# A change to a kernel

A Trainium2 kernel in raw Bass. Each change is traced through the code before it is run; then its result is given, and at the end why.

## The inputs

From the reference program:

~~~python
kernel_name = 'mk_gnn_resnorm_d2_gnn_r32_81ebd7'
~~~

The reference program's inputs, by name, type and shape:

~~~text
x: float32 [3125, 256]
src: int32 [53125]
dst: int32 [53125]
edge_attr_64: float32 [53125, 64]
edge_weight: float32 [53125]
L0_gnn_W1: float32 [256, 256]
L0_gnn_b1: float32 [256]
L0_gnn_W2: float32 [256, 256]
L0_gnn_b2: float32 [256]
L1_gnn_eps: float32 []
L1_gnn_ee_w1: float32 [64, 256]
L1_gnn_ee_b1: float32 [256]
L1_gnn_ee_w2: float32 [256, 256]
L1_gnn_ee_b2: float32 [256]
L1_gnn_w1: float32 [256, 1024]
L1_gnn_b1: float32 [1024]
L1_gnn_g1: float32 [1024]
L1_gnn_be1: float32 [1024]
L1_gnn_w2: float32 [1024, 1024]
L1_gnn_b2: float32 [1024]
L1_gnn_g2: float32 [1024]
L1_gnn_be2: float32 [1024]
L1_gnn_w3: float32 [1024, 256]
L1_gnn_b3: float32 [256]
L1_gnn_bn_g: float32 [256]
L1_gnn_bn_b: float32 [256]
~~~

## The kernel

This version passes the check below. Parts that the changes do not touch are left out, as marked.

~~~python
from contextlib import ExitStack
import concourse.bass as bass
from concourse import mybir
F32 = mybir.dt.float32
F32R = mybir.dt.float32r
I32 = mybir.dt.int32
ALU = mybir.AluOpType
ACT = mybir.ActivationFunctionType
AX_X = mybir.AxisListType.X
N, E, D, ED, H = 3125, 53125, 256, 64, 1024
P = 128
BLOCKS = -(-N // P)
TILES = E // N
LAST_ROWS = N - (BLOCKS - 1) * P
LAST_TILES = -(-E // P) - (BLOCKS - 1) * TILES
ROWS_PADDED = BLOCKS * P
EDGES_PADDED = BLOCKS * TILES * P
EDGES = [1, 4]
# ... lines 19 to 25 stand in the diff
AHEAD = 4
ENDING = 3
CHUNKS = [(0, 6), (6, 6), (12, 5)]
KD = D // 128
KH = H // 128
ROWS, LOW = 33, 32
LN_EPS = 1e-5
NORM_EPS = 1e-12
SLOPE = 0.2
SUMS = 10
def wait(eng, sem, value):
    if isinstance(value, int) and value <= 0:
        return
    eng.wait_ge(sem, value)
# ... lines 40 to 42 left out
        self.edge = edge
        self.steps = [(-1, TILES - edge, edge), (0, 0, 4)] + [(0, j, m) for j, m in PAIRS[2:]] + [(1, 0, edge)]
        self.slot = [0]
        for _, _, m in self.steps:
# ... lines 47 to 66 left out
OH_SLOTS = TILES + 2 * EDGES[-1]
OH_GROUPS = [(0, 0), (1, 1), (2, 3), (4, 5), (6, 8), (9, 9)]
# ... lines 69 to 83 left out
        ins = dve.tensor_scalar(out_[:, i, :], lanes, which[:, i:i + 1], None, ALU.is_equal)
# ... lines 85 to 90 left out
    first = 1 if isinstance(b, int) and b == 0 else 0
    last = LAST_PAIRS if is_last(b) else SUMS
# ... lines 93 to 101 left out
def block_at(p):
    return BLOCKS - 1 if isinstance(p, int) and p == 0 else p - 1
def sum_steps_at(p):
    first = 1 if isinstance(p, int) and p == 1 else 0
    last = LAST_PAIRS if isinstance(p, int) and p == 0 else SUMS
# ... lines 107 to 113 left out
def gnn_program(nc, x, xT, src, dst, weight, attrT, w1T, w2T, bias01, bias02, eps_in, ee_w1, ee_b1row, ee_b1,
# ... lines 115 to 118 left out
    table_dram = nc.dram_tensor("table_dram", (ROWS_PADDED + 1, 2 * D), F32).ap()
    with ExitStack() as keep:
        def sb(name, shape, dt, ctx=keep):
            return ctx.enter_context(nc.sbuf_tensor(name, shape, dt))
        def psum(name, shape, ctx):
            return ctx.enter_context(nc.psum_tensor(name, shape, F32))
        def sem(name, ctx=keep):
            return ctx.enter_context(nc.semaphore(name))
        dst_f = sb("dst_f", [P, BLOCKS, TILES], F32)
        rel = sb("rel", [P, BLOCKS, TILES], F32)
        lane = sb("lane", [P, 3 * P], F32)
# ... lines 130 to 139 stand in the diff
        with ExitStack() as ca:
            def sa(name, shape, dt):
                return sb(name, shape, dt, ca)
            def ma(name):
                return sem(name)
            oh = sb("oh", [P, OH_SLOTS, P], F32R)
# ... lines 146 to 150 left out
            attr = sa("attr", [ED + 1, TILES * P], F32)
            raw_base = nc.sbuf_base
# ... lines 153 to 161 stand in the diff
            holds = sa("holds", [1, len(EDGES)], F32)
            ones_c = sa("ones_c", [P, 1], F32)
# ... lines 164 to 170 stand in the diff
            b0_sum = sa("b0_sum", [ROWS, D], F32)
# ... lines 172 to 227 left out
            dd_end = [ma(f"dd_end{n}") for n in range(ENDING)]
            da_end = [ma(f"da_end{n}") for n in range(ENDING)]
            x1_stored, hb_stored = ma("x1_stored"), ma("hb_stored")
# ... lines 231 to 237 stand in the diff
            N_CONST = 16 * 14
# ... lines 239 to 252 left out
            def one(k):
                return bass.ds(k, 1)
            def piece(ap, k, m):
# ... lines 256 to 261 stand in the diff
            def m2(name):
                return sem(name)
            def place(address):
                assert nc.sbuf_base <= address
                if nc.sbuf_base < address:
                    s2(f"unused{address}", [P, (address - nc.sbuf_base) // 4], F32)
                assert nc.sbuf_base == address
            assert nc.sbuf_base == weights_base
            w1_low = s2("w1_low", [128, KD, H], F32R)
            w2_low = s2("w2_low", [128, KH, H], F32R)
# ... lines 272 to 300 stand in the diff
            bs = [s2(f"bs{n}", [P, 2, 6], F32) for n in range(2)]
            mv = [s2(f"mv{n}", [P, 8], F32) for n in range(2)]
# ... lines 303 to 347 left out
            pieces = [(w1_raw[:, k, :], w1_high[:, k, :], w1_low[:, k, :]) for k in range(KD)]
# ... lines 349 to 373 stand in the diff
                    return (a2, a1)[layer]
                return (a1, a2)[layer]
# ... lines 376 to 379 left out
        def _(sp):
# ... lines 381 to 506 left out
            with sp.If(lvl > 0):
# ... lines 508 to 514 stand in the diff
                    load_near_attr(1, c)
                weights = [(load_w2, k) for k in range(KH)] + [(load_w1, k) for k in range(KD)]
# ... lines 517 to 534 left out
                load_xr(BLOCKS - 2)
# ... lines 536 to 541 stand in the diff
                store_hb(BLOCKS - 2, 1)
                store_hb(BLOCKS - 1, 0)
                second_near()
            with sp.Else():
                sp.wait_ge(prep, 3)
                sp.dma_start(table_dram[ZERO_ROW:ZERO_ROW + 1, :].rearrange("r (k n) -> (r k) n", n=P),
                             zero_oh[0:2 * D // P, :]).then_inc(zero_stored, 16)
# ... lines 549 to 571 left out
        def _(pool):
# ... lines 573 to 629 left out
            def second_stage():
# ... lines 631 to 645 left out
                def row_gather(path, p, b, j):
                    if path.row_free(p, j // 2) > 0:
                        pool.wait_ge(sum_done, path.row_free(p, j // 2))
                        pool.nop(nofuse=True)
                    pool.indirect_dma_start(
                        out=grow[:, j, :].bitcast(F32), out_offset=None, in_=table_dram,
# ... lines 652 to 699 stand in the diff
                        row_gather(path, BLOCKS, last, j)
                def general_program():
                    pool.wait_ge(zero_stored, 16)
                    pool.wait_ge(table_stored, 16 * BLOCKS)
                    pool.wait_ge(edge_dense, BLOCKS)
# ... lines 705 to 718 left out
        def _(pe):
# ... lines 720 to 739 left out
            def near_step(path, b, c, bank):
# ... lines 741 to 754 left out
                mm.then_inc(summed, near_inc(b, c))
            def turn(b):
                pe.wait_ge(s_ready, b + 1)
                wait(pe, sT_ready, b)
# ... lines 759 to 765 stand in the diff
                        pe.wait_ge(consts, N_CONST)
# ... lines 767 to 772 stand in the diff
                elif part < 2 * KD:
                    if k == 0:
                        pe.wait_ge(sT_ready, b + 1)
                    mm = pe.matmul(ps_d[:, 0:D], sT[:, k * P:(k + 1) * P], w2T_sb[:, k, :], start=False,
                                   stop=(k == KD - 1))
                    if k == KD - 1:
                        mm.then_inc(dense, 1)
                else:
                    if k == 0 and edge_bank(b) is ps_w:
                        after(pe, dd_of, b - 1, HB_MADE)
# ... lines 783 to 794 stand in the diff
                        edge_layer(q, k)
# ... lines 796 to 805 stand in the diff
                    near_step(path, b, SUMS - 1, bank)
# ... lines 807 to 832 left out
            def general_program():
# ... lines 834 to 837 left out
                def general_block(b):
# ... lines 839 to 843 left out
                    with pe.Fori(0, BLOCKS) as n:
                        q = b * BLOCKS + n
                        for k, (j0, m) in enumerate(PAIRS):
# ... lines 847 to 851 left out
                            mm.then_inc(summed, 1)
                    turn(b)
                    for part in range(3 * KD):
                        products(b, part)
                general_block(0)
# ... lines 857 to 885 stand in the diff
                    pe.wait_ge(prep2, 3)
                    for bank in [ps_z[layer][:, n, :] for layer in range(2) for n in range(2)] + [ps_y[:, :]]:
                        for half in range(2):
                            mm = pe.matmul(bank[:, half * D:(half + 1) * D], zero2[:, :], zrow[:, :], start=half == 0,
                                           stop=half == 1, skip_group_check=True)
                    mm.then_inc(banks_written, 1)
                def add_tile(j, slot, start, stop):
                    return pe.matmul(ps_s[:, :], oh[:, slot, :], grow[:, j, :], start=start, stop=stop,
                                     skip_group_check=True)
                def first_step(path, c):
                    _, j0, m = path.steps[c]
                    for j in range(j0, j0 + m):
                        pe.wait_ge(got[j], 16)
# ... lines 899 to 906 stand in the diff
                        mm.then_inc(sum_done, 1)
                    else:
                        mm.then_inc(sum_done, SUMS - LAST_PAIRS)
# ... lines 910 to 931 left out
                def layer1(b, n):
                    if n == 0:
                        pe.wait_ge(hT_ready, b + 1)
                    pe.wait_ge(z_open[0][n], b + 1)
                    cols = slice(n * 512, (n + 1) * 512)
                    for k in range(KD):
                        mm = three(ps_z[0][:, n, :], [hT[:, a, k * P:(k + 1) * P] for a in range(2)],
                                   [w[:, k, cols] for w in (w1_high, w1_low)], k == KD - 1)
                    mm.then_inc(z_done[0], 1)
# ... lines 941 to 975 left out
                def turn_z(path, layer, b, half, free=None):
# ... lines 977 to 990 left out
                    mm.then_inc(turned2[layer], 1)
                def is_late(i):
                    return isinstance(i, int) and 0 < i <= LATE
                def sums(path, p, first, end):
                    for c in sum_steps_at(p):
# ... lines 996 to 1032 stand in the diff
                        sums(path, i, LATE_SUM, SUMS)
# ... lines 1034 to 1142 left out
        def _(act):
# ... lines 1144 to 1148 left out
            def weight_highs(first, end):
                for whole, high_part, _ in pieces[first:end]:
                    act.activation(high_part, whole, ACT.Copy).then_inc(w_high, 1)
# ... lines 1152 to 1170 left out
            def norm(b):
                made, at = da_of(b)
                after(act, dd_of, b, 1)
                act.activation(sq[:, :], o[:, :], ACT.Square, accum_out=st[:, 0:1]).then_inc(made, 1)
                act.wait_ge(made, at + 2)
                act.activation(st[:, 1:2], st[:, 0:1], ACT.Sqrt).then_inc(made, 1)
            def deviation(b):
                after(act, dd_of, b, 6)
                act.activation(st[:, 5:6], st[:, 4:5], ACT.Sqrt, bias=ln_eps[:, :]).then_inc(da_of(b)[0], 1)
# ... lines 1180 to 1186 stand in the diff
                        highs(path, q, q, k)
                    if exists(b - 2) and s == 0:
# ... lines 1189 to 1198 stand in the diff
                for k in range(LEAD):
                    highs(path, 0, 0, k)
                for b in range(BLOCKS - 2):
                    near_block(path, b, b % 2)
# ... lines 1203 to 1208 stand in the diff
                highs(path, last, last, 3)
# ... lines 1210 to 1212 left out
                act.wait_ge(w_in, 16 * (KD + KH + 2))
                act.wait_ge(edge_net, NP * last + LAST_PAIRS)
# ... lines 1215 to 1219 left out
                weight_highs(0, 1)
# ... lines 1221 to 1229 stand in the diff
                        for k in range(NP):
# ... lines 1231 to 1239 left out
            def second_stage():
# ... lines 1241 to 1245 left out
                def open_z(layer, b, n):
                    wait(act, zn_ready[layer][n], b)
                    at = layer * H + n * 512
                    act.activation(ps_z[layer][:, n, :], bias[:, at:at + 512], ACT.Copy)\
                       .then_inc(z_open[layer][n], 1)
# ... lines 1251 to 1253 left out
                def h_high(b):
                    act.wait_ge(h_turned, b + 1)
                    wait(act, z_done[0], 2 * b)
                    act.activation(hT[:, 0, :], ps_tr[:, 0, 0:KD * P], ACT.Copy).then_inc(hT_high, 1)
                def deviation(layer, b):
                    act.wait_ge(ln[layer], LN * b + 3)
                    act.activation(mv[layer][:, 2:3], mv[layer][:, 1:2], ACT.Sqrt, bias=ln_eps[:, :])\
                       .then_inc(std[layer], 1)
                def normalize(layer, b, free=None):
                    act.wait_ge(ln[layer], LN * (b + 1))
                    if free:
                        act.wait_ge(turned2[free[0]], 2 * (free[1] + 1))
                    elif layer == 0:
                        wait(act, turned2[1], 2 * b)
                    else:
                        act.wait_ge(turned2[0], 2 * (b + 1))
                    act.activation(zn[:, 0:512], z_of(layer, b)[:, 0, :], ACT.Identity,
                                   bias=mv[layer][:, 4:5], scale=mv[layer][:, 3:4]).then_inc(zn_ready[layer][0], 1)
# ... lines 1272 to 1355 left out
                def last_blocks():
# ... lines 1357 to 1374 left out
                    finish_std(LAST - 1, 1)
# ... lines 1376 to 1399 stand in the diff
                    for i in range(1, LATE + 1):
# ... lines 1401 to 1436 left out
        def _(dve):
# ... lines 1438 to 1573 left out
            def near_block(path, b, bank, places=range(NP)):
# ... lines 1575 to 1579 left out
                for s in places:
# ... lines 1581 to 1601 left out
                    if s == 6 and exists(b + 1):
# ... lines 1603 to 1608 stand in the diff
                    dve.wait_ge(high, k + 1)
# ... lines 1610 to 1612 left out
                near_oh(path, 0, 1)
# ... lines 1614 to 1620 stand in the diff
                near_block(path, before, 1, range(NP - 1))
# ... lines 1622 to 1671 left out
            def second_stage():
                def enter():
                    dve.memset(zero2[:, :], 0.0).then_inc(prep2, 1)
                    dve.memset(zrow[:, :], 0.0).then_inc(prep2, 1)
                    dve.tensor_copy(ident_r[:, :], ident[:, :]).then_inc(prep2, 1)
                def weight_lows(first, end):
                    for n in range(first, end):
# ... lines 1679 to 1687 stand in the diff
                dst2 = dst_f[:, :, :].rearrange("p b j -> p (b j)")
                def near_oh(path, p, group):
                    steps = [c for c in range(OH_GROUPS[group][0], OH_GROUPS[group][1] + 1) if c in sum_steps_at(p)]
                    if not steps:
                        return
                    wait(dve, sum_done, SUMS * (p - 1) + steps[-1] + 1)
                    span, j0, _ = path.steps[steps[0]]
                    m = sum(path.steps[c][2] for c in steps)
                    equal(dve, oh[:, path.slot[steps[0]]:path.slot[steps[0]] + m, :],
                          lane[:, (1 - span) * P:(2 - span) * P], rel2[:, tile_cols(block_at(p) + span, j0, m)], m)\
                        .then_inc(oh2_ready, sum(sum_inc_at(p, c) for c in steps))
                def take_h(b, steps, loaded):
                    dve.wait_ge(sum_done, steps)
# ... lines 1701 to 1706 stand in the diff
                    dve.wait_ge(h_half, loaded)
                    dve.tensor_tensor(h[:, :], ps_s[:, D:2 * D], h[:, :], ALU.add).then_inc(h_ready, 1)
# ... lines 1709 to 1726 left out
                def normalize(layer, b, free=None):
                    if free:
                        dve.wait_ge(turned2[free[0]], 2 * (free[1] + 1))
                    elif layer == 0:
                        wait(dve, turned2[1], 2 * b)
                    else:
                        dve.wait_ge(turned2[0], 2 * (b + 1))
                    m = mv[layer]
                    dve.tensor_scalar(zn[:, 512:H], z_of(layer, b)[:, 1, :], m[:, 0:1], m[:, 3:4], ALU.subtract,
                                      ALU.mult).then_inc(zn_ready[layer][1], 1)
# ... lines 1737 to 1864 left out
                def last_blocks():
# ... lines 1866 to 1894 left out
                    finish1(LAST)
# ... lines 1896 to 1922 stand in the diff
# ... lines 1923 to 2011 left out
~~~

## The check

Each version is built for the chip and then run in the instruction-level simulator with its race detector on. The run must end, and the outputs must be finite and agree with the reference within bounds. A version can fail by a data race, a semaphore race, a deadlock, NaN or inf, wrong values, a read of memory that it has not written, or a refusal by the build. The simulator fills memory that was never written with NaN and refuses most reads of bytes that still belong to an earlier tile.

## Change 1, to the kernel above

~~~diff
--- before.py
+++ after.py
@@ -19,7 +19,9 @@
 PAIRS = [(0, 2), (2, 2), (4, 2), (6, 2), (8, 2), (10, 2), (12, 2), (14, 2), (16, 1)]
 NP = len(PAIRS)
 LAST_PAIRS = LAST_TILES // 2
-ABSENT = (BLOCKS - 2) * P
+FIRST_COUNT = 2
+ABSENT_BLOCKS = 3
+ABSENT = (BLOCKS - ABSENT_BLOCKS) * P
 ZERO_ROW = ROWS_PADDED
 assert LAST_TILES % 2 == 0
 LEAD = 3
@@ -130,10 +132,8 @@
         level = sb("level", [1, 1], I32)
         src_all = sb("src_all", [P, BLOCKS * TILES], I32)
         ident = sb("ident", [P, P], F32)
-        early_src = sb("early_src", [P, LAST_TILES], F32)
-        early_far = sb("early_far", [P, LAST_TILES], F32)
-        early_gap = sb("early_gap", [P, LAST_TILES], F32)
-        early_idx = sb("early_idx", [P, LAST_TILES], I32)
+        early_src = sb("early_src", [P, TILES], F32)
+        early_idx = sb("early_idx", [P, TILES], I32)
         w_in = sem("w_in")
         eps_t = sb("eps_t", [P, 1], F32)
         ln_eps = sb("ln_eps", [P, 1], F32)
@@ -153,9 +153,20 @@
             raw = sa("raw", [P, TILES, D], F32)
             msg_base = nc.sbuf_base
             msg = sa("msg", [P, TILES, 2, 2 * D], F32R)
-            dst_i = sa("dst_i", [P, BLOCKS, TILES], I32)
-            base = sa("base", [P, BLOCKS * TILES], F32)
-            bad = sa("bad", [P, len(EDGES), BLOCKS, TILES], F32)
+            spare_base = nc.sbuf_base
+            with ExitStack() as ci:
+                dst_i = sb("dst_i", [P, BLOCKS, TILES], I32, ci)
+                base = sb("base", [P, BLOCKS * TILES], F32, ci)
+                bad = sb("bad", [P, len(EDGES), BLOCKS, TILES], F32, ci)
+                spare_end = nc.sbuf_base
+            assert nc.sbuf_base == spare_base
+            squares = sa("squares", [P, 3 * P], F32)
+            source_oh = sa("source_oh", [P, 3 * P], F32R)
+            target_oh = sa("target_oh", [P, P], F32R)
+            counts = [sa(f"counts{p}", [P, ABSENT_BLOCKS * P], F32R) for p in range(2)]
+            early_far, early_gap = sa("early_far", [P, TILES], F32), sa("early_gap", [P, TILES], F32)
+            if nc.sbuf_base < spare_end:
+                sa("spare", [P, (spare_end - nc.sbuf_base) // 4], F32)
             w_sb = sa("w_sb", [P, BLOCKS * TILES], F32)
             idx = [sa(f"idx{c}", [P, m], I32) for c, (_, m) in enumerate(CHUNKS)]
             bad_sum = sa("bad_sum", [P, len(EDGES)], F32)
@@ -164,7 +175,6 @@
             zero_oh = sa("zero_oh", [P, P], F32)
             b0_raw = sa("b0_raw", [ROWS, 2, D], F32)
             we1 = sa("we1", [ED + 1, D], F32)
-            early_end = nc.sbuf_base
             w1T_sb = sa("w1T_sb", [128, KD, D], F32)
             w2T_sb = sa("w2T_sb", [128, KD, D], F32)
             we2 = sa("we2", [128, KD, D], F32)
@@ -231,7 +241,9 @@
             table_stored = ma("table_stored")
             zero_made, zero_stored = ma("zero_made"), ma("zero_stored")
             early_ready, source_ready = ma("early_ready"), ma("source_ready")
+            target_ready, squared = ma("target_ready"), ma("squared")
             counted, counts_copied = ma("counted"), ma("counts_copied")
+            row_in, absent_added = ma("row_in"), ma("absent_added")
             DD = 11
             DA = 5
             X_READ, TABLE_MADE, HB_MADE = 4, 10, 11
@@ -256,6 +268,22 @@
                 return ap[bass.ds(k * m, m), :].rearrange("(k p) n -> p k n", p=128)
             def rows(ap, b):
                 return ap[bass.ds(b * P, P), :]
+            def early_tiles(path, p):
+                if p == 0:
+                    return [(BLOCKS - 1, j) for j in range(LAST_TILES)] + \
+                           [(BLOCKS - 2, j) for j in range(TILES - path.edge, TILES)]
+                return [(0, j) for j in range(LAST_TILES, TILES - path.edge)]
+            def early_column(path, b, j):
+                if b == 0:
+                    return j - LAST_TILES
+                return TILES - LAST_TILES - path.edge + b * TILES + j - ((BLOCKS - 1) * TILES - path.edge)
+            def counted_tile(path, n):
+                behind = early_tiles(path, 1)
+                if n < len(behind):
+                    return (1, n == 0, n == len(behind) - 1) + behind[n]
+                ahead = early_tiles(path, 0)
+                n -= len(behind)
+                return (0, n == 0, n == len(ahead) - 1) + ahead[n]
         with ExitStack() as cb:
             def s2(name, shape, dt):
                 return sb(name, shape, dt, cb)
@@ -272,29 +300,29 @@
             w3_low = s2("w3_low", [128, KH, D], F32R)
             w1_high = s2("w1_high", [128, KD, H], F32R)
             a1 = s2("a1", [128, 2, KH, P], F32R)
-            ident_r = s2("ident_r", [P, P], F32R)
+            zero2 = s2("zero2", [P, P], F32)
             place(raw_base + 8 * 4 * D)
             bias = s2("bias", [P, 2 * H + D], F32)
-            w3_high = s2("w3_high", [128, KH, D], F32R)
-            a2 = s2("a2", [128, 2, KH, P], F32R)
-            aF = [s2(f"aF{n}", [128, KH, P], F32) for n in range(2)]
-            zn = s2("zn", [P, H], F32)
+            place(msg_base)
+            w2_high = s2("w2_high", [128, KH, H], F32R)
+            place(msg_base + 8 * 16 * D)
+            grow = s2("grow", [P, TILES, 2 * D], F32R)
             hT = s2("hT", [128, 2, KD * P], F32R)
-            counts = hT[:, 1, :]
+            place(spare_base)
             bng, bnb = s2("bng", [P, D], F32), s2("bnb", [P, D], F32)
-            place(msg_base + 8 * 16 * D)
-            w2_high = s2("w2_high", [128, KH, H], F32R)
-            source_oh = w2_high[:, 3:5, :].rearrange("p a (j n) -> p (a j) n", n=2 * P)
-            place(msg_base + 16 * 16 * D)
-            assert nc.sbuf_base + LAST_TILES * 8 * D <= early_end
-            grow = s2("grow", [P, TILES, 2 * D], F32R)
-            zero2 = s2("zero2", [P, P], F32)
-            zrow = s2("zrow", [P, D], F32)
-            hbx = s2("hbx", [P, D], F32)
             x1f = s2("x1f", [P, D], F32)
-            h = s2("h", [P, D], F32)
+            ident_r = s2("ident_r", [P, P], F32R)
             t = s2("t", [P, D], F32)
             v = s2("v", [P, D], F32)
+            zrow = s2("zrow", [P, D], F32)
+            w3_high = s2("w3_high", [128, KH, D], F32R)
+            far_row = w3_high[:, 0:2, :].rearrange("p a d -> p (a d)")
+            aF1 = s2("aF1", [128, KH, P], F32)
+            a2 = s2("a2", [128, 2, KH, P], F32R)
+            aF = [s2("aF0", [128, KH, P], F32), aF1]
+            zn = s2("zn", [P, H], F32)
+            hbx = s2("hbx", [P, D], F32)
+            h = s2("h", [P, D], F32)
             g1, be1 = s2("g1", [128, KH], F32), s2("be1", [128, KH], F32)
             g2, be2 = s2("g2", [128, KH], F32), s2("be2", [128, KH], F32)
             idx2 = [s2(f"idx2_{c}", [P, m], I32) for c, (_, m) in enumerate(CHUNKS)]
@@ -349,25 +377,35 @@
             pieces += [(w2_raw[:, k, :], w2_high[:, k, :], w2_low[:, k, :]) for k in range(KH)]
             pieces += [tuple(w[:, k:k + KH // 2, :] for w in (w3_raw, w3_high, w3_low)) for k in (0, KH // 2)]
             N_SPLIT = len(pieces)
-            HALVES = 2 * N_SPLIT
             LAYER_1, LAYER_2 = 2 * KD, 2 * (KD + KH)
-            assert HALVES == LAYER_2 + 4
+            HALVES = LAYER_2 + 2
+            FIRST_HALVES = LAYER_1 + KH
+            def half_of(m):
+                if m < LAYER_1:
+                    return m // 2, m % 2
+                return KD + (m - LAYER_1) % KH, (m - LAYER_1) // KH
             def flat(part, half):
                 if len(part.shape) == 3:
                     part = part.rearrange("p a b -> p (a b)")
                 return part[:, half * 512:(half + 1) * 512]
             LAST = BLOCKS - 1
             def half_bank(m):
-                if m < 2:
-                    return ps_z[0][:, m, :]
+                if m < 4:
+                    return ps_z[m // 2][:, m % 2, :]
+                if m < 8:
+                    return (ps_y[:, :], ps_tr[:, 1, :], ps_z[1][:, 0, :], ps_z[1][:, 1, :])[m - 4]
                 if m < 14:
-                    return (ps_z[1][:, 0, :], ps_z[1][:, 1, :], ps_y[:, :], ps_tr[:, 1, :])[(m - 2) % 4]
+                    return (ps_y[:, :], ps_z[1][:, 1, :])[m % 2]
                 return (ps_y[:, :], ps_z[0][:, 0, :], ps_z[0][:, 1, :])[(m - 14) % 3]
             def half_bank_free(m):
                 if m < 6:
                     return 0
+                if m < 8:
+                    return m - 3
+                if m < 9:
+                    return 5
                 if m < 14:
-                    return m - 3
+                    return m - 1
                 return (13, 0, 0)[m - 14] if m < 17 else m - 2
             def a_of(layer, p):
                 if isinstance(p, int) and (layer, p) in ((0, LAST), (1, LAST - 1)):
@@ -508,7 +546,7 @@
                 load_xs(0)
                 load_xT(0)
                 sp.wait_ge(zero_made, 1)
-                for b in range(BLOCKS - 2, BLOCKS):
+                for b in range(BLOCKS - ABSENT_BLOCKS, BLOCKS):
                     sp.dma_start(rows(table_dram, b), s_r[:, :]).then_inc(zero_stored, 16)
                 sp.dma_start(table_dram[ZERO_ROW:ZERO_ROW + 1, :], s_r[0:1, :]).then_inc(zero_stored, 16)
                 for c in range(3):
@@ -536,6 +574,8 @@
                 load_xT(BLOCKS - 1)
                 store_table(BLOCKS - 3, 0)
                 load_xr(BLOCKS - 1)
+                sp.wait_ge(table_stored, 16 * (BLOCKS - 2))
+                sp.dma_start(far_row.bitcast(F32), rows(table_dram, BLOCKS - 3)).then_inc(row_in, 16)
                 store_hb(BLOCKS - 3, 0)
                 store_table(BLOCKS - 2, 1)
                 put_table(BLOCKS - 1, 0)
@@ -652,48 +692,31 @@
                         in_offset=bass.IndirectOffsetOnAxis(
                             ap=src_all[:, b * TILES + j:b * TILES + j + 1], axis=0),
                     ).then_inc(got[j], 16)
-                def early_sources(first):
-                    pool.tensor_copy(early_src[:, :], src_all[:, first:first + LAST_TILES]).then_inc(early_ready, 1)
-                    pool.wait_ge(early_ready, 1)
-                    pool.tensor_scalar(early_far[:, :], early_src[:, :], float(ABSENT), None, ALU.is_ge)\
-                        .then_inc(early_ready, 1)
-                    pool.tensor_scalar(early_gap[:, :], early_src[:, :], -1.0, float(ZERO_ROW), ALU.mult, ALU.add)\
-                        .then_inc(early_ready, 1)
-                    pool.wait_ge(early_ready, 3)
-                    pool.tensor_tensor(early_far[:, :], early_far[:, :], early_gap[:, :], ALU.mult)\
-                        .then_inc(early_ready, 1)
-                    pool.wait_ge(early_ready, 4)
-                    pool.tensor_tensor(early_far[:, :], early_far[:, :], early_src[:, :], ALU.add)\
-                        .then_inc(early_ready, 1)
-                    pool.wait_ge(early_ready, 5)
-                    pool.tensor_copy(early_idx[:, :], early_far[:, :]).then_inc(early_ready, 1)
-                    pool.tensor_scalar(early_src[:, :], early_src[:, :], float(-ABSENT), None, ALU.add)\
-                        .then_inc(early_ready, 1)
-                    pool.wait_ge(early_ready, 7)
-                    pool.wait_ge(summed, SUMS * LAST - 1)
-                    for j in range(LAST_TILES):
-                        ins = pool.tensor_scalar(source_oh[:, j, :], lane[:, P:3 * P], early_src[:, j:j + 1], None,
-                                                 ALU.is_equal)
-                    ins.then_inc(source_ready, 1)
-                def early_gathers():
-                    pool.wait_ge(s_ready, BLOCKS)
-                    pool.tensor_copy(ident_r[:, :], ident[:, :]).then_inc(prep2, 3)
-                    pool.wait_ge(zero_stored, 48)
-                    pool.wait_ge(table_stored, 16 * (BLOCKS - 2))
-                    for j in range(LAST_TILES):
+                def early_gathers(path, p):
+                    for b, j in early_tiles(path, p):
+                        if b == LAST:
+                            pool.wait_ge(summed, SUMS * (LAST - 1) + LAST_PAIRS + j // 4 + 1)
+                        elif b == LAST - 1:
+                            pool.wait_ge(summed, SUMS * LAST + 1)
+                        else:
+                            pool.wait_ge(summed, SUMS * (LAST - 1) + LAST_PAIRS + j // 4 + 1)
+                        pool.nop(nofuse=True)
+                        n = early_column(path, b, j)
                         pool.indirect_dma_start(
                             out=grow[:, j, :].bitcast(F32), out_offset=None, in_=table_dram,
-                            in_offset=bass.IndirectOffsetOnAxis(ap=early_idx[:, j:j + 1], axis=0),
+                            in_offset=bass.IndirectOffsetOnAxis(ap=early_idx[:, n:n + 1], axis=0),
                         ).then_inc(got[j], 16)
                 def near_program(path):
                     last = BLOCKS - 1
-                    early_sources(last * TILES)
-                    early_gathers()
+                    pool.wait_ge(early_ready, 6)
+                    pool.wait_ge(zero_stored, 16 * (ABSENT_BLOCKS + 1))
+                    pool.wait_ge(table_stored, 16 * (BLOCKS - ABSENT_BLOCKS))
+                    early_gathers(path, 0)
+                    early_gathers(path, 1)
                     pool.wait_ge(table_stored, 16 * BLOCKS)
-                    pool.wait_ge(edge_dense, BLOCKS)
-                    for j in range(TILES - path.edge, TILES):
-                        row_gather(path, 0, last - 1, j)
-                    for p in range(1, BLOCKS):
+                    for j in list(range(LAST_TILES)) + list(range(TILES - path.edge, TILES)):
+                        row_gather(path, 1, block_at(1), j)
+                    for p in range(2, BLOCKS):
                         for j in range(TILES):
                             row_gather(path, p, block_at(p), j)
                     for j in range(path.edge):
@@ -759,7 +782,14 @@
                 for n in range(4):
                     mm = pe.transpose(ps_t[:, n * P:(n + 1) * P], s_r[:, n * 128:(n + 1) * 128], ident[:, :])
                 mm.then_inc(s_turned, 1)
-            def products(b, part):
+            def count(acc, first, end, n, opens, closes):
+                pe.wait_ge(source_ready, n + 1)
+                pe.wait_ge(target_ready, n + 1)
+                for a in range(first, end):
+                    mm = pe.matmul(acc[:, (a - first) * P:(a - first + 1) * P], source_oh[:, a * P:(a + 1) * P],
+                                   target_oh[:, :], start=opens, stop=closes, skip_group_check=True)
+                return mm
+            def products(b, part, tile=None):
                 k = part % KD
                 if part < KD:
                     if isinstance(b, int) and b == 0 and k == 0:
@@ -767,6 +797,8 @@
                         pe.wait_ge(bias0_ready, 2)
                     if k == 0:
                         after(pe, dd_of, b - 1, 1)
+                        if tile is not None:
+                            count(ps_d[:, D:2 * D], 0, 2, *tile).then_inc(counted, 1)
                         pe.matmul(ps_d[:, 0:D], ones0[:, :], bias0[:, :], start=True, stop=False)
                         pe.wait_ge(xT_in, 16 * (b + 1))
                     pe.matmul(ps_d[:, 0:D], xTb[:, k, :], w1T_sb[:, k, :], start=False, stop=False)
@@ -783,12 +815,16 @@
                     elif k == 0:
                         pe.wait_ge(message, NP * (BLOCKS - 1) + b - (BLOCKS - 3) + 1)
                     if k == 0:
+                        if tile is not None:
+                            count(ps_w[:, D:D + P], 2, 3, *tile)
                         pe.matmul(edge_bank(b)[:, 0:D], ones0[:, :], bias1[:, :], start=True, stop=False)
                     mm = pe.matmul(edge_bank(b)[:, 0:D], sT[:, (KD + k) * P:(KD + k + 1) * P], we2[:, k, :],
                                    start=False, stop=(k == KD - 1))
                     if k == KD - 1:
                         mm.then_inc(edge_dense, 1)
             def near_block(path, b, bank):
+                n = b - FIRST_COUNT - 1
+                tile = (n,) + counted_tile(path, n)[1:3] if 0 <= n < TILES else None
                 for s in range(NP):
                     q, k = (b, s + LEAD) if s + LEAD < NP else (b + 1, s + LEAD - NP)
                     if has_pair(q, k):
@@ -796,10 +832,10 @@
                     if s in near_sum_steps(b):
                         near_step(path, b, s, bank)
                     if exists(b - 2) and s == 0:
-                        products(b - 2, 2 * KD)
+                        products(b - 2, 2 * KD, tile)
                         products(b - 2, 2 * KD + 1)
                     if exists(b - 1) and 3 <= s <= 6:
-                        products(b - 1, s - 3)
+                        products(b - 1, s - 3, tile if s == 3 else None)
                     if exists(b - 1) and s == 3:
                         turn(b - 1)
                 if SUMS - 1 in near_sum_steps(b):
@@ -857,29 +893,30 @@
                 with pe.Fori(1, BLOCKS) as b:
                     general_block(b)
             def second_stage():
-                def count_sources(path):
-                    pe.wait_ge(source_ready, 1)
-                    for n in range(2):
-                        for c in range(1, LAST_PAIRS):
-                            _, j0, m = path.steps[c]
-                            for j in range(j0, j0 + m):
-                                mm = pe.matmul(ps_sum[1][:, n * P:(n + 1) * P], source_oh[:, j, n * P:(n + 1) * P],
-                                               oh[:, path.slot[c] + j - j0, :], start=j == 0, stop=j == LAST_TILES - 1,
-                                               skip_group_check=True)
-                    mm.then_inc(counted, 1)
-                def add_absent():
-                    pe.wait_ge(dd_end[-2], TABLE_MADE)
-                    pe.wait_ge(dd_end[-1], TABLE_MADE)
-                    for n in range(2):
-                        for part in range(2):
-                            pe.matmul(ps_s[:, 0:D], counts[:, n * P:(n + 1) * P],
-                                      table[(LAST - 1 + n) % 2][:, part, :], start=False, stop=False,
-                                      skip_group_check=True)
+                def add_absent(p):
+                    pe.wait_ge(counts_copied, 4)
+                    for n in range(ABSENT_BLOCKS):
+                        if n == 0:
+                            pe.wait_ge(row_in, 16)
+                            row = far_row
+                        else:
+                            pe.wait_ge(dd_end[n], TABLE_MADE)
+                            row = table[(BLOCKS - ABSENT_BLOCKS + n) % 2][:, :, :].rearrange("p a d -> p (a d)")
+                        if p == 1:
+                            mm = pe.matmul(ps_s[:, :], counts[p][:, n * P:(n + 1) * P], row, start=False, stop=False,
+                                           skip_group_check=True)
+                            continue
+                        for half in range(2):
+                            mm = pe.matmul(ps_s[:, 0:D], counts[p][:, n * P:(n + 1) * P],
+                                           row[:, half * D:(half + 1) * D], start=False,
+                                           stop=n == ABSENT_BLOCKS - 1 and half == 1, skip_group_check=True)
+                    mm.then_inc(absent_added, 1)
                 def copy_highs(first, end):
                     for m in range(first, end):
-                        pe.wait_ge(w_high, m // 2 + 1)
+                        piece_at, half = half_of(m)
+                        pe.wait_ge(w_high, piece_at + 1)
                         wait(pe, w_ready, half_bank_free(m))
-                        pe.matmul(half_bank(m), ident_r[:, :], flat(pieces[m // 2][1], m % 2), start=True, stop=True,
+                        pe.matmul(half_bank(m), ident_r[:, :], flat(pieces[piece_at][1], half), start=True, stop=True,
                                   skip_group_check=True).then_inc(w_copied, 1)
                 def enter(made):
                     pe.wait_ge(*made)
@@ -899,8 +936,7 @@
                         for half in range(2):
                             mm = pe.matmul(ps_s[:, 0:D], oh[:, path.slot[c] + j - j0, :],
                                            grow[:, j, half * D:(half + 1) * D],
-                                           start=c == 1 and j == j0 and half == 0,
-                                           stop=c == 0 and j == j0 + m - 1 and half == 1, skip_group_check=True)
+                                           start=c == 1 and j == j0 and half == 0, stop=False, skip_group_check=True)
                     if c == 1:
                         mm.then_inc(sum_done, 2)
                     elif c > 1:
@@ -996,37 +1032,39 @@
                         if first <= c < end:
                             near_step(path, p, c)
                 def first_block(path):
-                    count_sources(path)
-                    first_step(path, 1)
+                    for c in (1, 2, 3, 0):
+                        first_step(path, c)
                     pe.wait_ge(prep2, 3)
-                    pe.wait_ge(counts_copied, 1)
                     copy_highs(0, 2)
-                    first_step(path, 2)
+                    add_absent(0)
                     pe.wait_ge(dd_end[-1], DD)
-                    copy_highs(2, 5)
-                    add_absent()
-                    first_step(path, 3)
-                    copy_highs(5, 8)
-                    first_step(path, 0)
+                    copy_highs(2, 4)
                     turn_h(path, 0)
-                    copy_highs(8, 13)
+                    copy_highs(4, 6)
+                    pe.wait_ge(w_ready, LAYER_1 - 1)
+                    layer1(0, 0)
+                    copy_highs(6, 7)
                     pe.wait_ge(w_ready, LAYER_1)
-                    layer1(0, 0)
-                    copy_highs(13, 14)
                     layer1(0, 1)
-                    copy_highs(14, 15)
+                    copy_highs(7, 9)
                     turn_z(path, 0, 0, 0)
-                    pe.wait_ge(w_ready, 14)
+                    pe.wait_ge(w_ready, 6)
                     turn_z(path, 0, 0, 1)
-                    copy_highs(15, 18)
+                    copy_highs(9, FIRST_HALVES)
                     layer2_with(0, 0, w2_high)
+                    copy_highs(FIRST_HALVES, 14)
                     sums(path, 1, 0, 2)
-                    copy_highs(18, 22)
+                    add_absent(1)
+                    pe.wait_ge(w_ready, FIRST_HALVES)
+                    layer2_with(0, 0, w2_low)
+                    copy_highs(14, 17)
+                    sums(path, 1, 2, SPLIT_SUM)
+                    copy_highs(17, 18)
+                    sums(path, 1, SPLIT_SUM, LATE_SUM)
+                    copy_highs(18, 19)
+                    sums(path, 1, LATE_SUM, SUMS)
+                    copy_highs(19, LAYER_2)
                     pe.wait_ge(w_ready, LAYER_2)
-                    layer2_with(0, 0, w2_low)
-                    sums(path, 1, 2, SPLIT_SUM)
-                    copy_highs(22, HALVES)
-                    sums(path, 1, SPLIT_SUM, SUMS)
                 def late_iteration(path, i):
                     if i > 1:
                         layer2(i - 1, 0)
@@ -1180,7 +1218,30 @@
             def table_high(b, par):
                 after(act, dd_of, b, 9)
                 act.activation(table[par][:, 0, :], tb[:, :], ACT.Copy).then_inc(da_of(b)[0], 1)
+            def source_one_hot(path, n):
+                b, j = counted_tile(path, n)[3:]
+                at = early_column(path, b, j)
+                if n == 0:
+                    act.wait_ge(early_ready, 7)
+                wait(act, counted, n)
+                act.activation(squares[:, :], lane[:, :], ACT.Square, bias=early_src[:, at:at + 1], scale=-1.0)\
+                   .then_inc(squared, 1)
+                act.wait_ge(squared, 2 * n + 1)
+                act.activation(source_oh[:, :], squares[:, :], ACT.Relu, bias=ones_c[:, :], scale=-1.0)\
+                   .then_inc(source_ready, 1)
+            def target_one_hot(path, n):
+                b, j = counted_tile(path, n)[3:]
+                span = -1 if b == BLOCKS - 2 else 0
+                act.wait_ge(source_ready, n + 1)
+                act.activation(squares[:, 0:P], lane[:, (1 - span) * P:(2 - span) * P], ACT.Square,
+                               bias=rel_columns[:, b * TILES + j:b * TILES + j + 1], scale=-1.0).then_inc(squared, 1)
+                act.wait_ge(squared, 2 * n + 2)
+                act.activation(target_oh[:, :], squares[:, 0:P], ACT.Relu, bias=ones_c[:, :], scale=-1.0)\
+                   .then_inc(target_ready, 1)
+            rel_columns = rel[:, :, :].rearrange("p b j -> p (b j)")
             def near_block(path, b, par):
+                n = b - FIRST_COUNT
+                done = counted_tile(path, n - 1) if 1 <= n <= TILES else (0, False, False)
                 for s in range(NP):
                     q, k = (b, s + LEAD) if s + LEAD < NP else (b + 1, s + LEAD - NP)
                     if has_pair(q, k) and not (is_last(q) and k >= LEAD - 1):
@@ -1189,10 +1250,21 @@
                         norm(b - 2)
                     if exists(b - 1) and s == 3:
                         turned(b - 1)
+                    if done[2] and s == 3:
+                        act.activation(counts[done[0]][:, 2 * P:3 * P], ps_w[:, D:D + P], ACT.Copy)\
+                           .then_inc(counts_copied, 1)
+                    if 0 <= n < TILES and s == 6:
+                        source_one_hot(path, n)
+                    if 0 <= n < TILES and s == 8:
+                        target_one_hot(path, n)
                     if exists(b - 2) and s == 4:
                         deviation(b - 2)
                     if exists(b - 2) and s == 7:
                         table_high(b - 2, par)
+                    if done[2] and s == 7:
+                        act.wait_ge(dense, b)
+                        act.activation(counts[done[0]][:, 0:2 * P], ps_d[:, D:2 * D], ACT.Copy)\
+                           .then_inc(counts_copied, 1)
                     if exists(b - 1) and s == 7:
                         leak(b - 1)
             def near_program(path):
@@ -1203,6 +1275,8 @@
                 before, last = BLOCKS - 2, BLOCKS - 1
                 near_block(path, before, 1)
                 norm(before - 1)
+                act.wait_ge(counted, TILES)
+                act.activation(ident_r[:, :], ident[:, :], ACT.Copy).then_inc(prep2, 3)
                 highs(path, last, last, 2)
                 turned(before)
                 deviation(before - 1)
@@ -1221,9 +1295,7 @@
                 deviation(last)
                 weight_highs(1, 2)
                 table_high(last, 0)
-                act.wait_ge(counted, 1)
-                act.activation(counts, ps_sum[1][:, 0:2 * P], ACT.Copy).then_inc(counts_copied, 1)
-                weight_highs(2, 6)
+                weight_highs(2, 4)
             def general_program():
                 def general_block(b):
                     with act.Fori(0, BLOCKS) as n:
@@ -1376,24 +1448,29 @@
                     finish_std(LAST, 0)
                     finish_std(LAST, 1)
                 def first_block():
+                    h_high(0)
                     act.wait_ge(bias_in[0], 16)
+                    act.wait_ge(w_ready, 1)
+                    open_z(0, 0, 0)
                     act.wait_ge(w_ready, 2)
-                    open_z(0, 0, 0)
                     open_z(0, 0, 1)
-                    weight_highs(6, 8)
-                    h_high(0)
-                    weight_highs(8, N_SPLIT)
-                    act.wait_ge(w_ready, 12)
+                    weight_highs(4, 8)
+                    deviation(0, 0)
+                    normalize(0, 0)
+                    act.wait_ge(w_ready, 7)
                     act.wait_ge(bias_in[1], 16)
                     open_z(1, 0, 0)
-                    open_z(1, 0, 1)
+                    weight_highs(8, KD + KH)
                     act.wait_ge(consts2, 96)
-                    deviation(0, 0)
-                    normalize(0, 0)
                     relu(0, 0, 0)
                     relu(0, 0, 1)
-                    act.wait_ge(w_ready, HALVES)
+                    act.wait_ge(w_ready, 14)
+                    open_z(1, 0, 1)
+                    act.wait_ge(absent_added, 2)
+                    weight_highs(KD + KH, N_SPLIT)
+                    act.wait_ge(w_ready, 19)
                     open_z(0, 1, 0)
+                    act.wait_ge(w_ready, LAYER_2)
                     open_z(0, 1, 1)
                 def near_program(path):
                     first_block()
@@ -1603,6 +1680,25 @@
                         near_oh(path, b + 1, 0)
                     if s == 1 and exists(b - 1):
                         take_s(b - 1, SUMS * b, 1 - bank)
+            def early_sources(path):
+                near_0 = TILES - LAST_TILES - path.edge
+                first = (BLOCKS - 1) * TILES - path.edge
+                dve.tensor_copy(early_src[:, 0:near_0], src_all[:, LAST_TILES:LAST_TILES + near_0])\
+                   .then_inc(early_ready, 1)
+                dve.tensor_copy(early_src[:, near_0:TILES], src_all[:, first:first + TILES - near_0])\
+                   .then_inc(early_ready, 1)
+                dve.wait_ge(early_ready, 2)
+                dve.tensor_scalar(early_gap[:, :], early_src[:, :], -1.0, float(ZERO_ROW), ALU.mult, ALU.add)\
+                   .then_inc(early_ready, 1)
+                dve.wait_ge(early_ready, 3)
+                dve.scalar_tensor_tensor(early_far[:, :], early_src[:, :], float(ABSENT), early_gap[:, :], ALU.is_ge,
+                                         ALU.mult).then_inc(early_ready, 1)
+                dve.wait_ge(early_ready, 4)
+                dve.tensor_tensor(early_far[:, :], early_far[:, :], early_src[:, :], ALU.add).then_inc(early_ready, 1)
+                dve.wait_ge(early_ready, 5)
+                dve.tensor_copy(early_idx[:, :], early_far[:, :]).then_inc(early_ready, 1)
+                dve.tensor_scalar(early_src[:, :], early_src[:, :], float(-ABSENT - P), None, ALU.add)\
+                   .then_inc(early_ready, 1)
             def near_program(path):
                 dve.memset(s_r[:, :], 0.0).then_inc(zero_made, 1)
                 for k in range(LEAD):
@@ -1614,7 +1710,8 @@
                 near_oh(path, 0, 2)
                 near_block(path, 0, 0)
                 constants()
-                dve.wait_ge(zero_stored, 48)
+                early_sources(path)
+                dve.wait_ge(zero_stored, 16 * (ABSENT_BLOCKS + 1))
                 for b in range(1, BLOCKS - 2):
                     near_block(path, b, b % 2)
                 before, last = BLOCKS - 2, BLOCKS - 1
@@ -1679,9 +1776,15 @@
                         whole, high_part, low_part = pieces[n]
                         dve.wait_ge(w_high, n + 1)
                         dve.tensor_tensor(low_part, whole, high_part.bitcast(F32), ALU.subtract).then_inc(w_ready, 1)
+                def direct_lows(first, end):
+                    for n in range(first, end):
+                        whole, high_part, low_part = pieces[n]
+                        dve.wait_ge(w_high, n + 1)
+                        dve.tensor_tensor(low_part, whole, high_part.bitcast(F32), ALU.subtract).then_inc(w_ready, 1)
                 def weight_lows_from_copies(first, end):
                     for m in range(first, end):
-                        whole, _, low_part = (flat(part, m % 2) for part in pieces[m // 2])
+                        piece_at, half = half_of(m)
+                        whole, _, low_part = (flat(part, half) for part in pieces[piece_at])
                         dve.wait_ge(w_copied, m + 1)
                         dve.tensor_tensor(low_part, whole, half_bank(m), ALU.subtract).then_inc(w_ready, 1)
                 rel2 = rel[:, :, :].rearrange("p b j -> p (b j)")
@@ -1701,6 +1804,7 @@
                     wait(dve, hb_in, 16 * loaded)
                     wait(dve, h_turned, b)
                     if isinstance(loaded, int) and loaded == 0:
+                        dve.wait_ge(absent_added, 1)
                         dve.tensor_tensor(h[:, :], ps_s[:, 0:D], hb[LAST % 2][:, :], ALU.add).then_inc(h_ready, 1)
                         return
                     dve.tensor_tensor(h[:, :], ps_s[:, 0:D], hbx[:, :], ALU.add).then_inc(h_half, 1)
@@ -1896,27 +2000,30 @@
                     finish2(LAST)
                     finish3(LAST)
                 def first_block(path):
-                    weight_lows_from_copies(0, 8)
                     take_h(0, SUMS, 0)
-                    weight_lows_from_copies(8, 10)
+                    weight_lows_from_copies(0, 2)
                     h_low(0)
-                    weight_lows_from_copies(10, 13)
+                    weight_lows_from_copies(2, 6)
                     stats(0, 0, 0)
-                    weight_lows_from_copies(13, 14)
+                    weight_lows_from_copies(6, 7)
                     stats(0, 0, 1)
                     scalars(0, 0)
                     normalize(0, 0)
-                    near_oh(path, 1, 0)
+                    weight_lows_from_copies(7, 9)
                     near_oh(path, 1, 1)
-                    weight_lows_from_copies(14, 15)
                     split(0, 0, 0)
+                    weight_lows_from_copies(9, 10)
                     split(0, 0, 1)
-                    weight_lows_from_copies(15, LAYER_2)
-                    for group in range(2, len(OH_GROUPS)):
-                        near_oh(path, 1, group)
-                    weight_lows_from_copies(LAYER_2, HALVES)
+                    weight_lows_from_copies(10, FIRST_HALVES)
+                    near_oh(path, 1, 2)
+                    weight_lows_from_copies(FIRST_HALVES, 14)
+                    near_oh(path, 1, 3)
+                    near_oh(path, 1, 4)
+                    near_oh(path, 1, 5)
+                    weight_lows_from_copies(14, LAYER_2)
+                    take_h(1, 2 * SUMS, 1)
+                    direct_lows(KD + KH, N_SPLIT)
                     dve.wait_ge(consts2, 96)
-                    take_h(1, 2 * SUMS, 1)
                 def near_program(path):
                     first_block(path)
                     for i in range(1, LATE + 1):
~~~

### Trace

1. Hunks in order.
   - Constants: ABSENT_BLOCKS=3, ABSENT=2816, FIRST_COUNT=2.
   - `early_src` and `early_idx` widen to 17 columns.
   - `dst_i`, `base` and `bad` move to a released stack; `squares`, `source_oh`, `target_oh`, two `counts`, `early_far` and `early_gap` reuse those bytes.
   - New semaphores: `target_ready`, `squared`, `row_in`, `absent_added`.
   - New helpers `early_tiles`, `early_column`, `counted_tile`.
   - Second-stage layout: `w2_high` at `msg_base`, `grow` at message tile 8, `far_row` inside `w3_high`.
   - `half_of` and `half_bank` renumbered.
   - SP zeroes 3 blocks and loads `far_row`.
   - Pool: new `early_gathers`.
   - PE: `count` inside `products`, new `add_absent`, new `first_block` order.
   - ACT: one-hots, copies of counts, `ident_r`.
   - DVE: `early_sources`, new `first_block` order.

2. Index helpers. BLOCKS=25, TILES=17, LAST_TILES=8. `early_tiles(path, 1)` has 9-edge tiles and `early_tiles(path, 0)` has 8+edge, 17 in all. For block 24, j=0, `early_column` gives 9; for block 23, j=17-edge, it gives 9-edge; for block 0, j=8, it gives 0. The columns are distinct and match the two copies in `early_sources`.

3. Layout. A message tile takes 16*D = 4096 bytes. `w2_high` is 8*1024*4 = 32768 bytes, exactly 8 tiles. `grow` (34816) plus `hT` (2048) fills tiles 8 to 16, so `place(spare_base)` meets the end of `msg`. `bng` to `zrow` add up to 6656, as do `squares` to `counts[1]`, so `w3_high` begins at `early_far`. `ident_r` lies on `target_oh`, and ACT writes it after `act.wait_ge(counted, TILES)`, which follows the last PE read of it.

4. Do the early gathers overwrite live messages? `grow[j]` lies in message tile 8+j//2, which is pair 4+j//4, read by step 4+j//4 of block 23. The wait `SUMS * (LAST - 1) + LAST_PAIRS + j // 4 + 1` is that step's count. With edge 4, tiles 13 to 16 are read again by step 0 of block 24, but the p=0 list ends by waiting for `SUMS * LAST + 1` before the p=1 list starts. Closed.

5. Is the semaphore bookkeeping of the gathers intact? Each `got[j]` receives one increment for p=0 on tiles 0..7 and 17-edge..16, and one for p=1 on every tile, as before. `first_step` runs (1, 2, 3, 0) and brings `sum_done` to 2, 3, 4, 10. `take_h(0, ...)` additionally waits for `absent_added` 1. `near_oh(path, 1, 0)` is gone, but p=1 has no step 0, so that call did nothing.

6. One-hots. `squares` is (src' - lane)² with src' = src - 2816 - 128; assuming lanes run from -128 to 255, `Relu(1 - squares)` is 1 on the matching lane and 0 elsewhere. The `squared` values 2n+1 and 2n+2 are each produced by ACT before they are awaited. The next write of `source_oh` follows `wait(act, counted, n)`, and `counted` is attached to the later of the two PE uses. `target_oh` follows in the same order. Closed.

7. Could the `far_row` DMA destroy live data? It covers 2048 bytes starting at `early_far`, hence `w_sb` and the first two `idx` tensors. SP waits for `table_stored` 16*23, meaning block 22's table is stored. `ones_c` lies beyond it, and has its last printed use by the one-hots at b=18. The reads of `w_sb` for block 24 stand in lines left out, so this stays a possibility only.

8. Now the accumulation of counts. `count` issues `start=opens, stop=closes`, where `opens` is `n == 0` for p=1 and the first ahead tile for p=0. One tile is counted per near block, from b=3 to b=19, so the sum must survive many blocks in `ps_d[:, D:2 * D]` and `ps_w[:, D:D + P]`. What else uses those banks in between?

9. In `products`, right after the count into `ps_d`, comes `pe.matmul(ps_d[:, 0:D], ones0[:, :], bias0[:, :], start=True, stop=False)`. With D=256, columns 0..255 and 256..511 of fp32 are 2048 bytes together, one bank. The Trainium skill's PSUM page states that a first matmul of a group clears the written bits of the whole 2 KiB bank on the quadrants it writes, whatever bytes it addresses, and that a later matmul without that flag overwrites where the bit is clear. This product writes all 128 partitions, so every quadrant is cleared.

10. By hand with edge 1: "behind" has 8 tiles, n=0..7.
    - b=3, n=0: a=0 and a=1 both start and write columns 256..511; the bias matmul then clears all bits of the bank.
    - b=4, n=1: `start=False`, the bits at 256..511 are clear, so tile 1's counts overwrite tile 0's. The bias matmul clears again.
    - b=10, n=7: tile 7's counts overwrite; `closes` is true.
    - ACT in block 10 at s=7 copies `ps_d[:, D:2 * D]`: only tile 7's counts, not the sum of eight.

    The ahead group, n=8..16, ends likewise with one tile of nine.

11. Might something restore the bits? Only TensorE matmuls change them, and no printed one between two counts addresses columns 256..511 of `ps_d`. The skill names disjoint columns as safe only when no later group in that bank uses the flag; here a flagged matmul runs every block. `ps_w` suffers the same whenever `edge_bank` is `ps_w`, through `edge_bank(b)[:, 0:D]` with `start=True`. `skip_group_check=True` means the group check is not expected to object.

12. Effect. The early gathers redirect every source at or above 2816 to the zero row; `add_absent` is meant to add them through `counts`. With most counts missing, about 309 of 3125 sources drop out of nearly all early-gathered tiles of blocks 24 and 0. The sums stay finite, and the error is a whole neighbour's row for many nodes, well beyond rounding.

13. Could another failure come first? The ACT copy of `ps_d` after `act.wait_ge(dense, b)` may run beside DVE's read of the same bank, whose lines are left out; that is possible, not shown. The `ps_w` copy at s=3 follows `turned(b - 1)`, and PE issues that turn after both edge products. The p=1 adds precede `sums(path, 1, 2, ...)` on the same PE stream, so `take_h(1, ...)` sees them.

14. Weighing. Addressing, overlays and waits close where printed. The cleared written bits hold on every schedule and give finite but wrong sums; the `w_sb` overlay and the shared bank reads are only possible. The forecast is wrong values in the first and last blocks.

Verdict before the run: it gives wrong values (chance of passing: 10 in 100).

### Result

The version failed with a data race.

~~~text
RaceCondition: Single-core race (core 0)
READ(hb0) without proper synchronization with prior op WRITE(hb0) which is DVE instruction #1464, but this READ is only synchronized with DVE instructions through #1463.
Prior Instruction I-25883 : DVE TensorScalarPtr wait:S[hb_stored]>=368 out=[dt.float32@hb0_set:[[256, 128], [1, 256]]] in=[dt.float32@x1_0_set:[[256, 128], [1, 256]], dt.float32@eps_t_set:[[1, 128], [1, 1]], dt.float32@ps_e2_set:[[512, 128], [1, 256]]] op0=AluOpType.mult reverse0=False op1=AluOpType.add reverse1=False apply_transpose=False is_tensor_scalar_addr=False is_scalar_tensor_tensor=True is_tensor_tensor_scan=False negate_second_output=False  update:S[dd_end2]++1
Current Instruction I-25886 : DVE TensorTensor wait:S[absent_added]>=1 out=[dt.float32@h_set:[[256, 128], [1, 256]]] in=[dt.float32@ps_s_set:[[512, 128], [1, 256]], dt.float32@hb0_set:[[256, 128], [1, 256]]] op=AluOpType.add  update:S[h_ready]++1
~~~

## Trying a fix

The current instruction I-25886 is `take_h(0, SUMS, 0)`: it reads `hb0`, that is `hb[LAST % 2]`, with LAST 24. The prior I-25883, also on DVE, writes `hb0` and raises `dd_end2`, the eleventh count (HB_MADE = DD = 11). DVE program order alone does not make the write visible. Before the change, `weight_lows_from_copies(0, 8)` ran first, and PE issued copies 2 to 4 only after `pe.wait_ge(dd_end[-1], DD)`, so their `w_copied` waits covered the write. The new `first_block` calls `take_h` first. Its `absent_added` wait reaches `dd_end[-1]` only at TABLE_MADE = 10, one count short. The repair can supply count 11 before this read. Waiting in the `loaded == 0` branch does so without delaying PE's additions; `take_h(1, ...)` uses `hbx` and needs no such wait.

~~~diff
--- before.py
+++ after.py
@@ -1806,4 +1806,5 @@
                     if isinstance(loaded, int) and loaded == 0:
                         dve.wait_ge(absent_added, 1)
+                        dve.wait_ge(dd_end[-1], DD)
                         dve.tensor_tensor(h[:, :], ps_s[:, 0:D], hb[LAST % 2][:, :], ALU.add).then_inc(h_ready, 1)
                         return
~~~

The wait names the semaphore and the count that the prior write raises, so the read is ordered after it. That write stands earlier in the DVE stream and needs nothing from `take_h`, so no deadlock arises. No space or other count changes. The remaining risk is the one in steps 8 to 12: `start=True` in `products` may clear the bits under the counts, and wrong values that the race hid would then show. Chance of passing: 50 in 100.

The patched version passed the check.

The run confirms that one wait for `DD` closes the reported race and that no other fault the check detects stands behind it; the patched version was not run on a chip. The patch cures the fault: it waits for the `hb0` write itself. It gives up no part of the change. The wrong values that the forecast expected did not show.

## Why change 1 failed

The deciding rule comes from the message and the Trainium skill's VectorE page: the check wants a wait that covers DVE's own earlier write, and the page shows that queue order alone does not make a DVE read of a DVE result safe. In the page's measurements one DVE op in between also removed the stale read.

Besides the copies, the `sum_done` wait in `take_h` gave cover in the passing kernel, since `first_step(path, 0)` came after PE's wait for `DD`. The change moved `first_step(path, 3)` and `first_step(path, 0)` ahead of that wait, and `take_h` ahead of `weight_lows_from_copies`, so both covers were lost.

Chip harm is unclear. The skill page measures stale same-engine reads for a tile's tail and for a scalar operand; a full-tile read in the writer's order is not among them, and was not run.

The trace in hindsight. Step 5 stopped short: "`take_h(0, ...)` additionally waits for `absent_added` 1" is true, but the step checked only counts. It never asked who writes `hb[LAST % 2]`, nor which order the moved calls had carried. Step 14's "Addressing, overlays and waits close where printed" was therefore false.

Step 14 forecast wrong values "on every schedule" from steps 10 to 12. The patched version keeps those `count` lines and the `start=True` bias product, and passed, so step 14's forecast of this check was false. The PSUM page's bank-wide clearing of written bits, which step 9 cites correctly, still says that these counts would be overwritten on a chip if both halves of `ps_d` share one bank, as step 9 takes them to; the allocation of `ps_d` stands in lines left out. The pass does not show whether the simulator kept the counts or the bounds admitted the error, and it settles nothing about the chip. Step 13 looked for other races, but only in `ps_d`, `ps_w` and the PE order.

To carry over. When work is moved ahead of other work or waits on an engine, list for each operand which wait covers its last write, including a write by that engine itself, and compare the semaphore value that a transitive wait carries with the value of that write.
